# A change to a kernel

A Trainium2 kernel in raw Bass. Each change is traced through the code before it is run; then its result is given, and at the end why.

## The inputs

From the reference program:

~~~python
kernel_name = 'mk_recurrent_d2_jaxref_r8_6eb784'
~~~

The reference program's inputs, by name, type and shape:

~~~text
L0_attn_x: float32 [4, 256, 256]
L0_attn_W_qkv: float32 [768, 256]
L0_attn_W_out: float32 [256, 256]
L0_ffn_lut: float32 [16]
L0_ffn_gate_idx: int32 [688, 256]
L0_ffn_up_idx: int32 [688, 256]
L0_ffn_down_idx: int32 [256, 688]
L1_attn_Wq: float32 [256, 256]
L1_attn_Wk: float32 [256, 256]
L1_attn_Wv: float32 [256, 256]
L1_attn_Wo: float32 [256, 256]
L1_ffn_gate_w: float32 [64, 256]
L1_ffn_w_gate: float32 [64, 176, 256]
L1_ffn_w_up: float32 [64, 176, 256]
L1_ffn_w_down: float32 [64, 256, 176]
L1_ffn_sh_gate: float32 [352, 256]
L1_ffn_sh_up: float32 [352, 256]
L1_ffn_sh_down: float32 [256, 352]
~~~

## The kernel

This version passes the check below.

~~~python
from contextlib import ExitStack
import concourse.bass as bass
from concourse import mybir
P = 128
F32 = mybir.dt.float32
BF16 = mybir.dt.bfloat16
I32 = mybir.dt.int32
U32 = mybir.dt.uint32
ALU = mybir.AluOpType
ACT = mybir.ActivationFunctionType
AX = mybir.AxisListType
B, S, D = 4, 256, 256
N = B * S
NT = N // P
DC = D // P
HALF = 512
NH = N // HALF
HEAD0 = 16
OUT0_SCALE = HEAD0 ** -0.5
ATT_EPS = 1e-9
LN_EPS = 1e-5
INTER = 688
LUT = 16
FT = -(-INTER // P)
QKV_ORDER = [2, 3, 0, 1, 4, 5]
HEAD1 = 8
E = 64
TOPK = 6
CAP = 2 * (-(-N * TOPK // E))
F = 176
FS = 352
FST = -(-FS // P)
ROW = D + 2
FA = 112
FC = F - FA
REST = CAP - P
PAIRS = E // 2
UNROLL = 4
TURNS = PAIRS // UNROLL
REGION = N + P
REGIONS = 4
FAR = 65536.0
def fsize(t):
    return min(P, INTER - t * P)
def fssize(t):
    return min(P, FS - t * P)
def program(nc, x_d, wqkv_d, wout_d, lut_d, gidx_d, uidx_d, didx_d, wq_d, wk_d, wv_d, wo_d,
            gate_d, wgu_d, wda_d, wdc_d, shg_d, shu_d, shd_d, out_d, stage=2):
    ctx = ExitStack()
    with ctx:
        def sb(name, shape, dt=F32):
            return ctx.enter_context(nc.sbuf_tensor(name, shape, dt))
        def sem(name):
            return ctx.enter_context(nc.semaphore(name))
        ps = ctx.enter_context(nc.psum_tensor("ps", [P, 8, 512], F32))
        x_sb = sb("x_sb", [P, NT, D])
        xT = sb("xT", [P, DC, N])
        stats = sb("stats", [P, NT, 6])
        mv = sb("mv", [P, NT, 2])
        rstd = sb("rstd", [P, NT])
        R = sb("R", [P, 12900])
        gu_idx = R[:, 0:2752].bitcast(I32).rearrange("p (g c o) -> p g c o", g=2, c=DC)
        didx = R[:, 2752:4288].bitcast(I32).rearrange("p (f o) -> p f o", f=FT)
        onehot0 = R[:, 4288:5056].bitcast(BF16).rearrange("p (b n) -> p b n", b=2)
        bidx = R[:, 5056:6432].bitcast(BF16).rearrange("p (g c o) -> p g c o", g=2, c=DC)
        dterm = R[:, 6432:6432 + 2 * FT * D].rearrange("p (b f o) -> p b f o", b=2, f=FT)
        xn0 = R[:, 9504:9504 + NT * D].rearrange("p (t d) -> p t d", t=NT)
        rows = R[:, 0:NT * TOPK * ROW].rearrange("p (t k r) -> p t k r", t=NT, k=TOPK)
        A = sb("A", [P, 8704])
        q_sb = A[:, 0:2048].rearrange("p (c n) -> p c n", c=DC)
        k_sb = A[:, 2048:4096].rearrange("p (c n) -> p c n", c=DC)
        kv_sb = A[:, 4096:6144].rearrange("p (c n) -> p c n", c=DC)
        kc_sb = A[:, 6144:8192].rearrange("p (c n) -> p c n", c=DC)
        mixed = A[:, 0:2048].rearrange("p (t d) -> p t d", t=NT)
        shared = A[:, 2048:4096].rearrange("p (t d) -> p t d", t=NT)
        scores = A[:, 4096:4608].rearrange("p (t e) -> p t e", t=NT)
        place = A[:, 4608:5120].rearrange("p (t e) -> p t e", t=NT)
        chosen = A[:, 5120:5376].bitcast(BF16).rearrange("p (t e) -> p t e", t=NT)
        onehot = A[:, 5376:6912].bitcast(BF16).rearrange("p (t k e) -> p t k e", t=NT, k=TOPK)
        picked = A[:, 6912:8448].rearrange("p (t k e) -> p t k e", t=NT // 2, k=TOPK)
        xe = A[:, 4096:4096 + 2 * 3 * ROW].rearrange("p (b j r) -> p b j r", b=2, j=3)
        xeT = A[:, 5644:5644 + 2 * 768].rearrange("p (b c n) -> p b c n", b=2, c=DC)
        ha = A[:, 7180:7180 + 768].rearrange("p (b n) -> p b n", b=2)
        H = sb("H", [P, 6144])
        wqkv = H[:, 0:1536].rearrange("p (c m) -> p c m", c=DC)
        h0 = H[:, :].rearrange("p (f n) -> p f n", f=FT)
        qk = H[:, 0:4096].rearrange("p (t n) -> p t n", t=NT)
        vT = H[:, 4096:6144].rearrange("p (c n) -> p c n", c=DC)
        h1 = H[:, 0:FST * N].rearrange("p (f n) -> p f n", f=FST)
        hc = H[:, 4096:4096 + 768].rearrange("p (b n) -> p b n", b=2)
        W = sb("W", [P, 4288])
        wgu0 = W[:, 0:2752].rearrange("p (g c o) -> p g c o", g=2, c=DC)
        wd0 = W[:, 2752:4288].rearrange("p (f o) -> p f o", f=FT)
        wqk = W[:, 0:1024].rearrange("p (c m) -> p c m", c=DC)
        wv = W[:, 1024:1536].rearrange("p (c m) -> p c m", c=DC)
        wo = W[:, 1536:2048].rearrange("p (c m) -> p c m", c=DC)
        shg = W[:, 2048:2752].rearrange("p (c m) -> p c m", c=DC)
        shu = W[:, 2752:3456].rearrange("p (c m) -> p c m", c=DC)
        shd = W[:, 3456:4224].rearrange("p (f m) -> p f m", f=FST)
        wout = sb("wout", [P, DC, D])
        L = sb("L", [P, 4096])
        keep = L[:, 0:1024]
        silu0 = L[:, 1024:2048].rearrange("p (b n) -> p b n", b=2)
        gate0 = L[:, 2048:2560].rearrange("p (b n) -> p b n", b=2)
        attn = L[:, 0:2048].rearrange("p (b c n) -> p b c n", b=B, c=DC)
        vmix = L[:, 2048:3072].rearrange("p (b c n) -> p b c n", b=2, c=DC)
        silu1 = L[:, 3072:4096].rearrange("p (b n) -> p b n", b=2)
        ye = L[:, 0:1536].rearrange("p (b j d) -> p b j d", b=2, j=3)
        sa = L[:, 1536:2304].rearrange("p (b n) -> p b n", b=2)
        sc = L[:, 2304:3072].rearrange("p (b n) -> p b n", b=2)
        ring = sb("ring", [P, UNROLL, 2 * DC * 2 * F + 4 * D])
        rgu = [ring[:, u, 0:2 * DC * 2 * F].rearrange("p (e c m) -> p e c m", e=2, c=DC) for u in range(UNROLL)]
        rda = [ring[:, u, 1408:1920].rearrange("p (e d) -> p e d", e=2) for u in range(UNROLL)]
        rdc = [ring[:, u, 1920:2432].rearrange("p (e d) -> p e d", e=2) for u in range(UNROLL)]
        sums = R[:, 0:REGIONS * NT * D].rearrange("p (g t d) -> p g t d", g=REGIONS, t=NT)
        zeros = sb("zeros", [P, 2 * ROW])
        gatew = sb("gatew", [P, DC, E])
        before = sb("before", [P, P], BF16)
        ones = sb("ones", [P, P], BF16)
        ie = sb("ie", [P, E])
        first_slot = sb("first_slot", [P, E])
        token = sb("token", [P, NT])
        spare = sb("spare", [P, 1])
        region = sb("region", [P, 3])
        peak = sb("peak", [P, NT])
        total = sb("total", [P, NT])
        top = sb("top", [P, NT, 8])
        top_i = sb("top_i", [P, NT, 8], U32)
        top_f = sb("top_f", [P, NT, TOPK])
        addr = sb("addr", [P, NT, TOPK])
        addr_u = sb("addr_u", [P, NT * TOPK], U32)
        amax = sb("amax", [P, B, DC])
        asum = sb("asum", [P, B, DC])
        target = sb("target", [P, UNROLL, 3], U32)
        weight = sb("weight", [P, 2, 3])
        lut = sb("lut", [P, LUT])
        ident = sb("ident", [P, P])
        s_xin = [sem(f"s_xin{t}") for t in range(NT // 2)]
        s_wqkv = sem("s_wqkv")
        s_wout = sem("s_wout")
        s_lut = sem("s_lut")
        s_gidx = [sem("s_gidx"), sem("s_uidx")]
        s_didx = sem("s_didx")
        s_pool = sem("s_pool")
        s_ident = sem("s_ident")
        s_keep = sem("s_keep")
        s_pad = sem("s_pad")
        s_dve = sem("s_dve")
        s_stat = sem("s_stat")
        s_root = sem("s_root")
        s_xn = sem("s_xn")
        s_tr = sem("s_tr")
        s_xTa = sem("s_xTa")
        s_xTb = sem("s_xTb")
        s_qkv = sem("s_qkv")
        s_neg = sem("s_neg")
        s_e = sem("s_e")
        s_kv = sem("s_kv")
        s_att = sem("s_att")
        s_dec = sem("s_dec")
        s_dact = sem("s_dact")
        s_gu = sem("s_gu")
        s_sg = sem("s_sg")
        s_h = sem("s_h")
        s_o = sem("s_o")
        s_g = sem("s_g")
        s_x1 = sem("s_x1")
        s_zero = sem("s_zero")
        s_fill = sem("s_fill")
        s_cst1 = sem("s_cst1")
        s_gatew = sem("s_gatew")
        s_w1a = sem("s_w1a")
        s_w1b = sem("s_w1b")
        s_xn1 = sem("s_xn1")
        s_rows = sem("s_rows")
        s_log = sem("s_log")
        s_sub = sem("s_sub")
        s_exp = sem("s_exp")
        s_mask = sem("s_mask")
        s_pos = sem("s_pos")
        s_addr = sem("s_addr")
        s_scat = sem("s_scat")
        s_job = sem("s_job")
        s_fa = sem("s_fa")
        s_fd = sem("s_fd")
        s_nmax = sem("s_nmax")
        s_at = sem("s_at")
        s_gu1 = sem("s_gu1")
        s_sg1 = sem("s_sg1")
        s_h1 = sem("s_h1")
        s_we = [sem(f"s_we{u}") for u in range(UNROLL)]
        s_xe = [sem(f"s_xe{b}") for b in range(2)]
        s_te = sem("s_te")
        s_te0 = sem("s_te0")
        s_te1 = sem("s_te1")
        s_meta = sem("s_meta")
        s_gue = sem("s_gue")
        s_se = sem("s_se")
        s_he = sem("s_he")
        s_de = sem("s_de")
        s_ya = sem("s_ya")
        s_yd = sem("s_yd")
        s_add = [sem(f"s_add{j}") for j in range(3)]
        s_go = sem("s_go")
        s_added = sem("s_added")
        s_sum = [sem(f"s_sum{hf}") for hf in range(NH)]
        s_fin = sem("s_fin")
        s_gate1 = sem("s_gate1")
        s_res = sem("s_res")
        s_out = sem("s_out")
        x_t = x_d.rearrange("b (t p) d -> p (b t) d", p=P)
        out_t = out_d.rearrange("b (t p) d -> p (b t) d", p=P)
        SPLIT = 3
        CUT = [(0, SPLIT * P), (SPLIT * P, INTER)]
        GU = [(f, hf) for f in range(FT) for hf in range(NH)]
        half = [slice(hf * HALF, (hf + 1) * HALF) for hf in range(NH)]
        TH = NT // NH
        JOBS = ([("qk", t) for t in range(NT)] + [("v", i) for i in range(DC * NH)] + [("score", b) for b in range(B)]
                + [("vmix", b) for b in range(B)] + [("mixed", b) for b in range(B)] + [("shared", b) for b in range(B)])
        BY_DVE = ("vmix",)
        def bank_free(eng, j):
            if j >= 4:
                by_dve = JOBS[j - 4][0] in BY_DVE
                n = sum((kind in BY_DVE) == by_dve for kind, _ in JOBS[:j - 3])
                eng.wait_ge(s_fd if by_dve else s_fa, n)
        GU1 = [(f, hf) for f in range(FST) for hf in range(NH)]
        slots = nc.dram_tensor("slots", (E * CAP, ROW), F32, kind="Internal").ap()
        sums_d = nc.dram_tensor("sums", (REGIONS * REGION, D), F32, kind="Internal").ap()
        slots_p = slots.rearrange("(q e s) r -> q s e r", e=2, s=CAP)
        SCAT = NT * TOPK
        block = ctx.enter_context(nc.Block())
        def turns(eng, body):
            with eng.Fori(0, TURNS - 1) as i:
                body(i * UNROLL, i, False)
            body((TURNS - 1) * UNROLL, TURNS - 1, True)
        def linker(eng, s):
            n = [0]
            def link(ins):
                n[0] += 1
                ins.then_inc(s, 1)
                eng.wait_ge(s, n[0])
            return link
        @block.sync
        def _(sp):
            for t in range(0, NT, 2):
                sp.dma_start(x_sb[:, t:t + 2], x_t[:, t:t + 2]).then_inc(s_xin[t // 2], 16)
            sp.dma_start(gu_idx[:, 0], gidx_d.rearrange("(c p) o -> p c o", p=P)).then_inc(s_gidx[0], 16)
            sp.dma_start(wqkv, wqkv_d.rearrange("(c p) m -> p c m", p=P)).then_inc(s_wqkv, 16)
            sp.dma_start(gu_idx[:, 1], uidx_d.rearrange("(c p) o -> p c o", p=P)).then_inc(s_gidx[1], 16)
            sp.dma_start(didx[:, 0:FT - 1],
                         didx_d[0:(FT - 1) * P].rearrange("(f p) o -> p f o", p=P)).then_inc(s_didx, 16)
            sp.wait_ge(s_pad, 1)
            sp.dma_start(didx[0:fsize(FT - 1), FT - 1], didx_d[(FT - 1) * P:INTER]).then_inc(s_didx, 16)
            sp.dma_start(wout[:], wout_d.rearrange("(c p) m -> p c m", p=P)).then_inc(s_wout, 16)
            if stage == 0:
                sp.wait_ge(s_x1, NT)
                sp.dma_start(out_t, x_sb[:]).then_inc(s_out, 16)
                sp.wait_ge(s_out, 16)
                return
            sp.wait_ge(s_zero, 1)
            RP = E * CAP // P
            sp.dma_start(slots.rearrange("(p a b) r -> p a (b r)", p=P, b=2),
                         zeros[:].unsqueeze(1).broadcast_to((P, RP // 2, 2 * ROW))).then_inc(s_fill, 16)
            SR = REGIONS * REGION // P
            sp.dma_start(sums_d.rearrange("(p a b) r -> p a (b r)", p=P, b=2),
                         zeros[:, 0:2 * D].unsqueeze(1).broadcast_to((P, SR // 2, 2 * D))).then_inc(s_fill, 16)
            sp.dma_start(gatew[:], gate_d.rearrange("(c p) m -> p c m", p=P)).then_inc(s_gatew, 16)
            def load_weights(q, u):
                sp.dma_start(rgu[u], wgu_d[q]).then_inc(s_we[u], 16)
                sp.dma_start(rda[u][0:FA], wda_d[q]).then_inc(s_we[u], 16)
                sp.dma_start(rdc[u][0:FC], wdc_d[q]).then_inc(s_we[u], 16)
            def load_slots(q, b):
                sp.dma_start(xe[:, b, 0:3:2], slots_p[q, 0:P]).then_inc(s_xe[b], 16)
                for e in range(2):
                    sp.dma_start(xe[e * REST:(e + 1) * REST, b, 1], slots_p[q, P:CAP, e]).then_inc(s_xe[b], 16)
            for u in range(UNROLL):
                load_weights(u, u)
            sp.wait_ge(s_gu, len(GU))
            sp.dma_start(wqk[:, :, 0:D], wq_d.rearrange("(c p) m -> p c m", p=P)).then_inc(s_w1a, 16)
            sp.dma_start(wqk[:, :, D:2 * D], wk_d.rearrange("(c p) m -> p c m", p=P)).then_inc(s_w1a, 16)
            sp.dma_start(wv, wv_d.rearrange("(c p) m -> p c m", p=P)).then_inc(s_w1a, 16)
            sp.dma_start(wo, wo_d.rearrange("(c p) m -> p c m", p=P)).then_inc(s_w1a, 16)
            sp.dma_start(shg, shg_d.rearrange("(c p) m -> p c m", p=P)).then_inc(s_w1a, 16)
            sp.wait_ge(s_o, NT)
            sp.dma_start(shu, shu_d.rearrange("(c p) m -> p c m", p=P)).then_inc(s_w1b, 16)
            sp.dma_start(shd[:, 0:FST - 1], shd_d[0:(FST - 1) * P].rearrange("(f p) m -> p f m", p=P)).then_inc(s_w1b, 16)
            sp.dma_start(shd[0:fssize(FST - 1), FST - 1], shd_d[(FST - 1) * P:FS]).then_inc(s_w1b, 16)
            sp.wait_ge(s_scat, 16 * SCAT)
            for b in range(2):
                load_slots(b, b)
            def body(q, turn, last):
                for u in range(UNROLL):
                    if u < UNROLL - 2 or not last:
                        sp.wait_ge(s_te, q + (u + 1))
                        sp.wait_ge(s_meta, q + (u + 1))
                        load_slots(q + (u + 2), u % 2)
                    if not last:
                        sp.wait_ge(s_de, q + (u + 1))
                        load_weights(q + (u + UNROLL), u)
            turns(sp, body)
            for j in range(3):
                sp.wait_ge(s_add[j], 16 * PAIRS)
            sums_t = sums_d.rearrange("(g a p) d -> p g a d", p=P, g=REGIONS)
            for hf in range(NH):
                for g in range(REGIONS):
                    sp.dma_start(sums[:, g, hf * TH:(hf + 1) * TH],
                                 sums_t[:, g, 1 + hf * TH:1 + (hf + 1) * TH]).then_inc(s_sum[hf], 16)
            for hf in range(NH):
                sp.wait_ge(s_res, hf + 1)
                sp.dma_start(out_t[:, hf * TH:(hf + 1) * TH], x_sb[:, hf * TH:(hf + 1) * TH]).then_inc(s_out, 16)
            sp.wait_ge(s_out, 16 * NH)
        @block.gpsimd
        def _(pool):
            link = linker(pool, s_pool)
            link(pool.memset(ident[:], 0.0))
            pool.affine_select(out=ident[:], in_=ident[:], compare_op=ALU.not_equal, fill=1.0, base=0,
                               pattern=[[-1, P]], channel_multiplier=1).then_inc(s_ident, 1)
            pool.memset(didx[:, FT - 1], 0).then_inc(s_pad, 1)
            link(pool.memset(keep, 1.0))
            pool.memset(keep.rearrange("p (b s) -> p b s", b=B)[:, :, 0:1], 0.0).then_inc(s_keep, 1)
            if stage:
                pool.memset(zeros[:], 0.0).then_inc(s_zero, 1)
                link(pool.memset(before[:], 1.0))
                pool.affine_select(out=before[:], in_=before[:], compare_op=ALU.is_gt, fill=0.0, base=0,
                                   pattern=[[1, P]], channel_multiplier=-1)
                pool.memset(ones[:], 1.0)
                pool.iota(ie[:], pattern=[[1, E]], base=0, channel_multiplier=0, allow_small_or_imprecise_dtypes=True)
                pool.iota(first_slot[:], pattern=[[CAP, E]], base=0, channel_multiplier=0,
                          allow_small_or_imprecise_dtypes=True)
                pool.iota(token[:], pattern=[[P, NT]], base=P, channel_multiplier=1, allow_small_or_imprecise_dtypes=True)
                pool.iota(spare[:], pattern=[[0, 1]], base=0, channel_multiplier=1, allow_small_or_imprecise_dtypes=True)
                for j, g in enumerate((0, 1, 3)):
                    ins = pool.memset(region[:, j:j + 1], float(g * REGION))
                link(ins)
                pool.memset(region[REST:P, 1:2], float(2 * REGION)).then_inc(s_cst1, 1)
                pool.wait_ge(s_cst1, 1)
            pool.wait_ge(s_lut, 16)
            pool.wait_ge(s_didx, 32)
            link(pool.tensor_scalar(wd0, didx, 0.0, lut[:, 0:1], ALU.is_equal, ALU.mult))
            for k in range(1, LUT):
                link(pool.tensor_scalar(dterm[:, k % 2], didx, float(k), lut[:, k:k + 1], ALU.is_equal, ALU.mult))
                ins = pool.tensor_tensor(wd0, wd0, dterm[:, k % 2], ALU.add)
                if k < LUT - 1:
                    link(ins)
                else:
                    ins.then_inc(s_dact, 1)
            if not stage:
                return
            pool.wait_ge(s_fill, 32)
            for t in range(NT):
                pool.wait_ge(s_rows, t + 1)
                if t % TH == 0:
                    pool.wait_ge(s_addr, t // TH + 1)
                for k in range(TOPK):
                    n = t * TOPK + k
                    pool.indirect_dma_start(
                        out=slots, out_offset=bass.IndirectOffsetOnAxis(ap=addr_u[:, n:n + 1], axis=0),
                        in_=rows[:, t, k], in_offset=None, bounds_check=E * CAP - 1, oob_is_err=False
                    ).then_inc(s_scat, 16)
            def body(q, turn, last):
                for u in range(UNROLL):
                    for j in (0, 2, 1):
                        if j != 1:
                            pool.wait_ge(s_ya, 2 * q + (2 * u + 1 + j // 2))
                        else:
                            pool.wait_ge(s_yd, q + (u + 1))
                        pool.wait_ge(s_add[j], 16 * q + 16 * u)
                        pool.sem_inc(s_go)
                        pool.indirect_dma_start(
                            out=sums_d, out_offset=bass.IndirectOffsetOnAxis(ap=target[:, u, j:j + 1], axis=0),
                            in_=ye[:, u % 2, j], in_offset=None, compute_op=ALU.add,
                            engine_sem=s_added if j == 1 else None).then_inc(s_add[j], 16)
            turns(pool, body)
        @block.scalar
        def _(act):
            act.dma_start(lut[:], lut_d.rearrange("(a l) -> a l", a=1).broadcast_to((P, LUT))).then_inc(s_lut, 16)
            act.wait_ge(s_stat, 1)
            act.activation(rstd[:], rstd[:], ACT.Sqrt).then_inc(s_root, 1)
            for hf in range(NH):
                act.wait_ge(s_tr, TH * (hf + 1))
                act.copy(xT[:, 1, half[hf]], ps[:, 2 + hf]).then_inc(s_xTb, 1)
            for i in range(2 * DC * NH):
                c, hf = i // NH % DC, i % NH
                relu, exp = ((k_sb, kv_sb), (q_sb, kc_sb))[i // (DC * NH)]
                act.wait_ge(s_qkv, i + 1)
                act.activation(exp[:, c, half[hf]], ps[:, 4 + i % 4], ACT.Relu, scale=-1.0).then_inc(s_neg, 1)
                act.wait_ge(s_neg, i + 1)
                act.activation(exp[:, c, half[hf]], exp[:, c, half[hf]], ACT.Exp, scale=-1.0)
                act.activation(relu[:, c, half[hf]], ps[:, 4 + i % 4], ACT.Relu).then_inc(s_e, 1)
            for j, (f, hf) in enumerate(GU):
                m = fsize(f)
                act.wait_ge(s_gu, j + 1)
                if j >= 2:
                    act.wait_ge(s_h, j - 1)
                act.activation(silu0[0:m, j % 2], ps[0:m, 2 * (j % 2)], ACT.Silu).then_inc(s_sg, 1)
            for t in range(NT):
                act.wait_ge(s_o, t + 1)
                if t >= 2:
                    act.wait_ge(s_x1, t - 1)
                act.activation(gate0[:, t % 2], ps[:, 4 + t % 4, D:2 * D], ACT.Silu).then_inc(s_g, 1)
            if not stage:
                return
            act.wait_ge(s_stat, 2)
            act.activation(rstd[:], rstd[:], ACT.Sqrt).then_inc(s_root, 1)
            for hf in range(NH):
                act.wait_ge(s_tr, NT + TH * (hf + 1))
                act.copy(xT[:, 1, half[hf]], ps[:, 2 + hf]).then_inc(s_xTb, 1)
            act.wait_ge(s_sub, 1)
            act.activation(scores, scores, ACT.Exp).then_inc(s_exp, 1)
            def take(j, out):
                act.wait_ge(s_job, j + 1)
                act.copy(out, ps[:, j % 4]).then_inc(s_fa, 1)
            for j, (kind, n) in enumerate(JOBS):
                if kind == "qk":
                    take(j, qk[:, n])
                    act.copy(rows[:, n, 1:TOPK, 0:D],
                             rows[:, n, 0:1, 0:D].broadcast_to((P, TOPK - 1, D))).then_inc(s_rows, 1)
                elif kind == "v":
                    take(j, vT[:, n // NH, half[n % NH]])
                elif kind == "score":
                    act.wait_ge(s_nmax, n + 1)
                    for c in range(DC):
                        ins = act.activation(attn[:, n, c], ps[:, j % 4, c * S:(c + 1) * S], ACT.Exp,
                                             bias=amax[:, n, c:c + 1], scale=HEAD1 ** -0.5, accum_out=asum[:, n, c:c + 1])
                    ins.then_inc(s_fa, 1)
                    if n == B - 1:
                        for i, (f, hf) in enumerate(GU1):
                            m = fssize(f)
                            act.wait_ge(s_gu1, i + 1)
                            if i >= 2:
                                act.wait_ge(s_h1, i - 1)
                            act.activation(silu1[0:m, i % 2], ps[0:m, 4 + 2 * (i % 2)], ACT.Silu).then_inc(s_sg1, 1)
                elif kind in ("mixed", "shared"):
                    out = mixed if kind == "mixed" else shared
                    take(j, out[:, 2 * n:2 * n + 2].rearrange("p t d -> p (t d)"))
            def take_slots(b, n):
                act.wait_ge(s_te, n)
                act.copy(xeT[:, b, 0], ps[:, 0, 0:384]).then_inc(s_te0, 1)
            take_slots(0, 1)
            def body(q, turn, last):
                for u in range(UNROLL):
                    b = u % 2
                    for e in range(2):
                        act.wait_ge(s_gue, 2 * q + (2 * u + e + 1))
                        cols = slice(e * CAP, (e + 1) * CAP)
                        act.activation(sa[0:FA, b, cols], ps[0:FA, 2 + 2 * e, 0:CAP], ACT.Silu)
                        act.activation(sc[0:FC, b, cols], ps[0:FC, 3 + 2 * e, 0:CAP], ACT.Silu).then_inc(s_se, 1)
                    if u < UNROLL - 1 or not last:
                        take_slots(1 - b, q + (u + 2))
                    act.wait_ge(s_de, q + (u + 1))
                    for i, j in enumerate((0, 2)):
                        act.wait_ge(s_added, q + u)
                        act.activation(ye[:, b, j], ps[:, 6, i * D:(i + 1) * D], ACT.Copy,
                                       scale=weight[:, b, j:j + 1]).then_inc(s_ya, 1)
            turns(act, body)
            for hf in range(NH):
                act.wait_ge(s_fin, hf + 1)
                v = sums[:, 0, hf * TH:(hf + 1) * TH]
                act.activation(v, v, ACT.Silu).then_inc(s_gate1, 1)
        @block.tensor
        def _(pe):
            def transposes(xn, ready):
                for t in range(NT):
                    pe.wait_ge(ready, t + 1)
                    for c in range(DC):
                        mm = pe.transpose(ps[:, 2 * c + t // TH, (t % TH) * P:(t % TH + 1) * P],
                                          xn(t)[:, c * P:(c + 1) * P], ident[:])
                    mm.then_inc(s_tr, 1)
            pe.wait_ge(s_ident, 1)
            transposes(lambda t: xn0[:, t], s_xn)
            pe.wait_ge(s_wqkv, 16)
            for i in range(3 * DC * NH):
                m, hf = QKV_ORDER[i // NH], i % NH
                pe.wait_ge(s_xTa, hf + 1)
                pe.wait_ge(s_xTb, hf + 1)
                if i >= 4:
                    pe.wait_ge(s_e, i - 3)
                for c in range(DC):
                    mm = pe.matmul(ps[:, 4 + i % 4], wqkv[:, c, m * P:(m + 1) * P], xT[:, c, half[hf]],
                                   start=c == 0, stop=c == DC - 1)
                mm.then_inc(s_qkv, 1)
            for j, (f, hf) in enumerate(GU):
                m = fsize(f)
                pe.wait_ge(s_dec, 1 if f < SPLIT else 2)
                if j >= 2:
                    pe.wait_ge(s_h, j - 1)
                for g in range(2):
                    for c in range(DC):
                        mm = pe.matmul(ps[0:m, 2 * (j % 2) + g], wgu0[:, g, c, f * P:f * P + m],
                                       xT[:, c, half[hf]], start=c == 0, stop=c == DC - 1)
                mm.then_inc(s_gu, 1)
            pe.wait_ge(s_wout, 16)
            pe.wait_ge(s_dact, 1)
            pe.wait_ge(s_att, DC)
            pe.wait_ge(s_h, len(GU))
            for t in range(NT):
                if t >= 4:
                    pe.wait_ge(s_x1, t - 3)
                tok = slice(t * P, (t + 1) * P)
                for c in range(DC):
                    pe.matmul(ps[:, 4 + t % 4, 0:D], kv_sb[:, c, tok], wout[:, c], start=c == 0, stop=c == DC - 1)
                for f in range(FT):
                    m = fsize(f)
                    mm = pe.matmul(ps[:, 4 + t % 4, D:2 * D], h0[0:m, f, tok], wd0[0:m, f],
                                   start=f == 0, stop=f == FT - 1)
                mm.then_inc(s_o, 1)
            if not stage:
                return
            transposes(lambda t: rows[:, t, 0], s_xn1)
            pe.wait_ge(s_gatew, 16)
            for t in range(NT):
                if t % TH == 0:
                    pe.wait_ge(s_xTa, NH + t // TH + 1)
                    pe.wait_ge(s_xTb, NH + t // TH + 1)
                for c in range(DC):
                    mm = pe.matmul(ps[:, 4, t * E:(t + 1) * E], xT[:, c, t * P:(t + 1) * P], gatew[:, c],
                                   start=c == 0, stop=c == DC - 1)
            mm.then_inc(s_log, 1)
            pe.wait_ge(s_w1a, 16 * 5)
            for j, (kind, n) in enumerate(JOBS):
                bank = ps[:, j % 4]
                bank_free(pe, j)
                if kind == "qk":
                    for c in range(DC):
                        mm = pe.matmul(bank, xT[:, c, n * P:(n + 1) * P], wqk[:, c], start=c == 0, stop=c == DC - 1)
                elif kind == "v":
                    if n == 0:
                        pe.wait_ge(s_mask, 1)
                        pe.wait_ge(s_cst1, 1)
                        pe.matmul(ps[:, 5], before[:], chosen.rearrange("p t e -> p (t e)"), start=True, stop=False)
                        for t in range(NT - 1):
                            mm2 = pe.matmul(ps[:, 5, (t + 1) * E:], ones[:],
                                            chosen[:, t:t + 1].broadcast_to((P, NT - 1 - t, E)),
                                            start=False, stop=t == NT - 2)
                        mm2.then_inc(s_pos, 1)
                    m, hf = n // NH, n % NH
                    for c in range(DC):
                        mm = pe.matmul(bank, wv[:, c, m * P:(m + 1) * P], xT[:, c, half[hf]], start=c == 0, stop=c == DC - 1)
                elif kind == "score":
                    if n == 0:
                        pe.wait_ge(s_fa, NT)
                    for m in range(DC):
                        for c in range(DC):
                            t = n * DC + c
                            mm = pe.matmul(bank[:, m * S:(m + 1) * S], qk[:, t, m * P:(m + 1) * P], qk[:, t, D:2 * D],
                                           start=c == 0, stop=c == DC - 1)
                elif kind == "vmix":
                    if n == 0:
                        pe.wait_ge(s_w1b, 16 * 3)
                        pe.wait_ge(s_addr, NH)
                        for i, (f, hf) in enumerate(GU1):
                            m = fssize(f)
                            if i >= 2:
                                pe.wait_ge(s_h1, i - 1)
                            for g, w in enumerate((shg, shu)):
                                for c in range(DC):
                                    mm3 = pe.matmul(ps[0:m, 4 + 2 * (i % 2) + g], w[:, c, f * P:f * P + m],
                                                    xT[:, c, half[hf]], start=c == 0, stop=c == DC - 1)
                            mm3.then_inc(s_gu1, 1)
                    pe.wait_ge(s_at, n + 1)
                    for m in range(DC):
                        for c in range(DC):
                            mm = pe.matmul(bank[:, m * D:(m + 1) * D], attn[:, n, c, m * P:(m + 1) * P], wo[:, c],
                                           start=c == 0, stop=c == DC - 1)
                elif kind == "mixed":
                    pe.wait_ge(s_fd, n + 1)
                    for i in range(2):
                        t = 2 * n + i
                        for c in range(DC):
                            mm = pe.matmul(bank[:, i * D:(i + 1) * D], vT[:, c, t * P:(t + 1) * P], vmix[:, n % 2, c],
                                           start=c == 0, stop=c == DC - 1)
                else:
                    pe.wait_ge(s_h1, len(GU1))
                    for i in range(2):
                        t = 2 * n + i
                        for f in range(FST):
                            m = fssize(f)
                            mm = pe.matmul(bank[:, i * D:(i + 1) * D], h1[0:m, f, t * P:(t + 1) * P], shd[0:m, f],
                                           start=f == 0, stop=f == FST - 1)
                mm.then_inc(s_job, 1)
            def transpose_slots(b, uses):
                pe.wait_ge(s_xe[b], 48 * uses)
                for j in range(3):
                    for c in range(DC):
                        mm = pe.transpose(ps[:, c, j * P:(j + 1) * P], xe[:, b, j, c * P:(c + 1) * P], ident[:])
                mm.then_inc(s_te, 1)
            pe.wait_ge(s_fa, sum(kind not in BY_DVE for kind, _ in JOBS))
            transpose_slots(0, 1)
            def body(q, turn, last):
                for u in range(UNROLL):
                    b = u % 2
                    pe.wait_ge(s_te0, q + (u + 1))
                    pe.wait_ge(s_te1, q + (u + 1))
                    pe.wait_ge(s_we[u], 48 * turn + 48)
                    for e in range(2):
                        tok = slice(e * CAP, (e + 1) * CAP)
                        for out, lo, m in ((ps[0:FA, 2 + 2 * e, 0:CAP], 0, FA),
                                           (ps[0:FA, 2 + 2 * e, CAP:2 * CAP], FA, FA),
                                           (ps[:, 3 + 2 * e, 0:CAP], 2 * FA, 2 * FC)):
                            for c in range(DC):
                                mm = pe.matmul(out, rgu[u][:, e, c, lo:lo + m], xeT[:, b, c, tok],
                                               start=c == 0, stop=c == DC - 1)
                        mm.then_inc(s_gue, 1)
                    if u < UNROLL - 1 or not last:
                        transpose_slots(1 - b, 2 * turn + ((u + 1) // 2 + 1))
                    pe.wait_ge(s_ya, 2 * q + 2 * u)
                    pe.wait_ge(s_yd, q + u)
                    for out, lo, m, e in ((ps[:, 6, 0:D], 0, P, 0), (ps[0:REST, 7, 0:D], P, REST, 0),
                                          (ps[REST:P, 7, 0:D], CAP, REST, 1), (ps[:, 6, D:2 * D], 2 * P, P, 1)):
                        pe.wait_ge(s_he, 2 * q + (2 * u + e + 1))
                        pe.matmul(out, ha[0:FA, b, lo:lo + m], rda[u][0:FA, e], start=True, stop=False)
                        mm = pe.matmul(out, hc[0:FC, b, lo:lo + m], rdc[u][0:FC, e], start=False, stop=True)
                    mm.then_inc(s_de, 1)
            turns(pe, body)
        @block.vector
        def _(dve):
            link = linker(dve, s_dve)
            def layernorm(layer, ready, write):
                for t in range(NT):
                    if ready is not None:
                        dve.wait_ge(ready[t // 2], 16)
                    ins = dve.bn_stats(stats[:, t], x_sb[:, t])
                link(ins)
                for t in range(NT):
                    ins = dve.bn_aggr(mv[:, t], stats[:, t])
                link(ins)
                dve.tensor_scalar(rstd[:], mv[:, :, 1], LN_EPS, None, ALU.add).then_inc(s_stat, 1)
                dve.wait_ge(s_root, layer + 1)
                link(dve.reciprocal(rstd[:], rstd[:]))
                for t in range(NT):
                    write(t)
            layernorm(0, s_xin, lambda t: dve.tensor_scalar(
                xn0[:, t], x_sb[:, t], mv[:, t, 0:1], rstd[:, t:t + 1], ALU.subtract, ALU.mult).then_inc(s_xn, 1))
            for hf in range(NH):
                dve.wait_ge(s_tr, TH * (hf + 1))
                dve.tensor_copy(xT[:, 0, half[hf]], ps[:, hf]).then_inc(s_xTa, 1)
            def inner(j):
                f, hf = GU[j]
                m = fsize(f)
                dve.wait_ge(s_sg, j + 1)
                dve.tensor_tensor(h0[0:m, f, half[hf]], ps[0:m, 2 * (j % 2) + 1], silu0[0:m, j % 2],
                                  ALU.mult).then_inc(s_h, 1)
            def look_up(g, cut, between):
                lo, hi = cut
                w = hi - lo
                idx = bidx[:, g, :, lo:hi]
                acc = wgu0[:, g, :, lo:hi]
                def mask(k):
                    return onehot0[:, k % 2, 0:DC * w].rearrange("p (c o) -> p c o", c=DC)
                link(dve.tensor_copy(idx, gu_idx[:, g, :, lo:hi]))
                dve.tensor_scalar(acc, idx, 0.0, lut[:, 0:1], ALU.is_equal, ALU.mult)
                link(dve.tensor_scalar(mask(1), idx, 1.0, None, ALU.is_equal))
                for k in range(1, LUT):
                    if k + 1 < LUT:
                        dve.tensor_scalar(mask(k + 1), idx, float(k + 1), None, ALU.is_equal)
                    ins = dve.scalar_tensor_tensor(acc, mask(k), lut[:, k:k + 1], acc, ALU.mult, ALU.add)
                    if k < LUT - 1:
                        link(ins)
                    if k in between:
                        inner(between[k])
                return ins
            dve.wait_ge(s_lut, 16)
            for g in range(2):
                dve.wait_ge(s_gidx[g], 16)
                ins = look_up(g, CUT[0], {})
            ins.then_inc(s_dec, 1)
            first = NH * SPLIT
            look_up(0, CUT[1], {5: 0, 10: 1, 14: 2})
            look_up(1, CUT[1], {5: 3, 10: 4, 14: 5}).then_inc(s_dec, 1)
            todo = list(range(first, len(GU)))
            dve.wait_ge(s_e, 2 * DC * NH)
            for relu, exp in ((k_sb, kv_sb), (q_sb, kc_sb)):
                for c in range(DC):
                    link(dve.tensor_scalar(exp[:, c], exp[:, c], 1.0, -1.0, ALU.min, ALU.add))
                    link(dve.scalar_tensor_tensor(relu[:, c], exp[:, c], 1.0, relu[:, c], ALU.add, ALU.add))
                inner(todo.pop(0))
            for c in range(DC):
                for hf in range(NH):
                    i = 2 * DC * NH + c * NH + hf
                    dve.wait_ge(s_qkv, i + 1)
                    ins = dve.tensor_tensor(kv_sb[:, c, half[hf]], ps[:, 4 + i % 4], k_sb[:, c, half[hf]], ALU.mult)
                link(ins)
                if c == 0:
                    dve.wait_ge(s_keep, 1)
                dve.tensor_tensor_scan(kc_sb[:, c], keep, k_sb[:, c], 0.0, ALU.mult, ALU.add)
                link(dve.tensor_tensor_scan(kv_sb[:, c], keep, kv_sb[:, c], 0.0, ALU.mult, ALU.add))
                inner(todo.pop(0))
                dve.tensor_tensor(kv_sb[:, c], kv_sb[:, c], q_sb[:, c], ALU.mult)
                link(dve.tensor_tensor(kc_sb[:, c], kc_sb[:, c], q_sb[:, c], ALU.mult))
                link(dve.tensor_scalar(kc_sb[:, c], kc_sb[:, c], ATT_EPS, None, ALU.add))
                link(dve.reciprocal(kc_sb[:, c], kc_sb[:, c]))
                dve.tensor_tensor(kv_sb[:, c], kv_sb[:, c], kc_sb[:, c], ALU.mult).then_inc(s_att, 1)
            for j in todo:
                inner(j)
            for t in range(NT):
                dve.wait_ge(s_g, t + 1)
                link(dve.scalar_tensor_tensor(gate0[:, t % 2], ps[:, 4 + t % 4, 0:D], OUT0_SCALE, gate0[:, t % 2],
                                              ALU.mult, ALU.mult))
                dve.tensor_tensor(x_sb[:, t], x_sb[:, t], gate0[:, t % 2], ALU.add).then_inc(s_x1, 1)
            if not stage:
                return
            dve.wait_ge(s_x1, NT)
            dve.wait_ge(s_dact, 1)
            layernorm(1, None, lambda t: dve.tensor_scalar(
                rows[:, t, 0, 0:D], x_sb[:, t], mv[:, t, 0:1], rstd[:, t:t + 1],
                ALU.subtract, ALU.mult).then_inc(s_xn1, 1))
            for hf in range(NH):
                dve.wait_ge(s_tr, NT + TH * (hf + 1))
                dve.tensor_copy(xT[:, 0, half[hf]], ps[:, hf]).then_inc(s_xTa, 1)
            dve.wait_ge(s_log, 1)
            logits = ps[:, 4].rearrange("p (t e) -> p t e", t=NT)
            link(dve.tensor_reduce(peak[:], logits, AX.X, ALU.max))
            dve.tensor_tensor(scores, logits, peak[:].unsqueeze(2).broadcast_to((P, NT, E)), ALU.subtract).then_inc(s_sub, 1)
            dve.wait_ge(s_exp, 1)
            link(dve.tensor_reduce(total[:], scores, AX.X, ALU.add))
            link(dve.reciprocal(total[:], total[:]))
            link(dve.tensor_tensor(scores, scores, total[:].unsqueeze(2).broadcast_to((P, NT, E)), ALU.mult))
            for t in range(NT):
                ins = dve.max(top[:, t], scores[:, t])
            link(ins)
            for t in range(NT):
                ins = dve.max_index(top_i[:, t], top[:, t], scores[:, t])
            link(ins)
            link(dve.tensor_copy(top_f[:], top_i[:, :, 0:TOPK]))
            dve.wait_ge(s_cst1, 1)
            link(dve.tensor_tensor(onehot.rearrange("p t k e -> p (t k) e"),
                                   ie[:].unsqueeze(1).broadcast_to((P, SCAT, E)),
                                   top_f[:].rearrange("p t k -> p (t k)").unsqueeze(2).broadcast_to((P, SCAT, E)),
                                   ALU.is_equal))
            with nc.allow_low_precision(reason="0 or 1"):
                dve.tensor_reduce(chosen, onehot.rearrange("p t k e -> p t e k"), AX.X, ALU.add).then_inc(s_mask, 1)
            link(dve.tensor_reduce(total[:], top[:, :, 0:TOPK], AX.X, ALU.add))
            link(dve.tensor_scalar(total[:], total[:], 1e-20, None, ALU.add))
            link(dve.reciprocal(total[:], total[:]))
            dve.tensor_tensor(rows[:, :, :, D + 1], top[:, :, 0:TOPK],
                              total[:].unsqueeze(2).broadcast_to((P, NT, TOPK)), ALU.mult)
            dve.tensor_copy(rows[:, :, :, D], token[:].unsqueeze(2).broadcast_to((P, NT, TOPK)))
            dve.wait_ge(s_pos, 1)
            pos = ps[:, 5].rearrange("p (t e) -> p t e", t=NT)
            link(dve.tensor_scalar(place, pos, float(CAP), FAR, ALU.is_ge, ALU.mult))
            link(dve.tensor_tensor(place, place, pos, ALU.add))
            link(dve.tensor_tensor(place, place, first_slot[:].unsqueeze(1).broadcast_to((P, NT, E)), ALU.add))
            for hf in range(NH):
                ts = slice(hf * TH, (hf + 1) * TH)
                for t in range(TH):
                    ins = dve.tensor_tensor(picked[:, t], onehot[:, hf * TH + t],
                                            place[:, hf * TH + t].unsqueeze(1).broadcast_to((P, TOPK, E)), ALU.mult)
                link(ins)
                link(dve.tensor_reduce(addr[:, ts], picked, AX.X, ALU.add))
                dve.tensor_copy(addr_u[:, hf * TH * TOPK:(hf + 1) * TH * TOPK],
                                addr[:, ts].rearrange("p t k -> p (t k)")).then_inc(s_addr, 1)
            first_score = JOBS.index(("score", 0))
            for n in range(B):
                j = first_score + n
                dve.wait_ge(s_job, j + 1)
                link(dve.tensor_reduce(amax[:, n], ps[:, j % 4].rearrange("p (c f) -> p c f", c=DC), AX.X, ALU.max))
                dve.tensor_scalar(amax[:, n], amax[:, n], -HEAD1 ** -0.5, None, ALU.mult).then_inc(s_nmax, 1)
            for n in range(B):
                dve.wait_ge(s_fa, first_score + n + 1)
                link(dve.reciprocal(asum[:, n], asum[:, n]))
                for c in range(DC):
                    ins = dve.tensor_scalar(attn[:, n, c], attn[:, n, c], asum[:, n, c:c + 1], None, ALU.mult)
                ins.then_inc(s_at, 1)
            for i, (f, hf) in enumerate(GU1):
                m = fssize(f)
                dve.wait_ge(s_sg1, i + 1)
                dve.tensor_tensor(h1[0:m, f, half[hf]], ps[0:m, 5 + 2 * (i % 2)], silu1[0:m, i % 2],
                                  ALU.mult).then_inc(s_h1, 1)
            first_mix = JOBS.index(("vmix", 0))
            for n in range(B):
                j = first_mix + n
                dve.wait_ge(s_job, j + 1)
                if n >= 2:
                    dve.wait_ge(s_job, JOBS.index(("mixed", n - 2)) + 1)
                dve.tensor_copy(vmix[:, n % 2].rearrange("p c d -> p (c d)"), ps[:, j % 4]).then_inc(s_fd, 1)
            def take_slots(u, uses, n):
                b = u % 2
                dve.wait_ge(s_xe[b], 48 * uses)
                dve.scalar_tensor_tensor(target[:, u], xe[:, b, :, D], spare[:, 0:1], region[:], ALU.max, ALU.add)
                dve.tensor_copy(weight[:, b], xe[:, b, :, D + 1]).then_inc(s_meta, 1)
                dve.wait_ge(s_te, n)
                dve.tensor_copy(xeT[:, b, 1], ps[:, 1, 0:384]).then_inc(s_te1, 1)
            take_slots(0, 1, 1)
            def body(q, turn, last):
                for u in range(UNROLL):
                    b = u % 2
                    for e in range(2):
                        cols = slice(e * CAP, (e + 1) * CAP)
                        dve.wait_ge(s_se, 2 * q + (2 * u + e + 1))
                        dve.tensor_tensor(ha[0:FA, b, cols], ps[0:FA, 2 + 2 * e, CAP:2 * CAP], sa[0:FA, b, cols], ALU.mult)
                        dve.tensor_tensor(hc[0:FC, b, cols], ps[FC:2 * FC, 3 + 2 * e, 0:CAP], sc[0:FC, b, cols],
                                          ALU.mult).then_inc(s_he, 1)
                    if u < UNROLL - 1 or not last:
                        dve.wait_ge(s_added, q + u)
                        take_slots((u + 1) % UNROLL, 2 * turn + ((u + 1) // 2 + 1), q + (u + 2))
                    dve.wait_ge(s_de, q + (u + 1))
                    dve.wait_ge(s_added, q + u)
                    dve.tensor_scalar(ye[:, b, 1], ps[:, 7, 0:D], weight[:, b, 1:2], None, ALU.mult).then_inc(s_yd, 1)
            turns(dve, body)
            for hf in range(NH):
                ts = slice(hf * TH, (hf + 1) * TH)
                dve.wait_ge(s_sum[hf], 16 * REGIONS)
                dve.tensor_tensor(sums[:, 0, ts], sums[:, 0, ts], sums[:, 1, ts], ALU.add)
                link(dve.tensor_tensor(sums[:, 2, ts], sums[:, 2, ts], sums[:, 3, ts], ALU.add))
                link(dve.tensor_tensor(sums[:, 0, ts], sums[:, 0, ts], sums[:, 2, ts], ALU.add))
                dve.tensor_tensor(sums[:, 0, ts], sums[:, 0, ts], shared[:, ts], ALU.add).then_inc(s_fin, 1)
            for hf in range(NH):
                ts = slice(hf * TH, (hf + 1) * TH)
                dve.wait_ge(s_gate1, hf + 1)
                link(dve.tensor_tensor(sums[:, 0, ts], sums[:, 0, ts], mixed[:, ts], ALU.mult))
                dve.tensor_tensor(x_sb[:, ts], x_sb[:, ts], sums[:, 0, ts], ALU.add).then_inc(s_res, 1)
def kernel(**inputs):
    import numpy as np
    import concourse.bacc as bacc
    from concourse.bass_utils import run_bass_kernel_spmd as run
    def T(name):
        return np.asarray(inputs[name]).swapaxes(-1, -2)
    PR, CH = PAIRS, DC
    wg, wu, wd = T("L1_ffn_w_gate"), T("L1_ffn_w_up"), T("L1_ffn_w_down")
    wgu = np.concatenate([wg[..., :FA], wu[..., :FA], wg[..., FA:], wu[..., FA:]], axis=-1)
    wgu = wgu.reshape(PR, 2, CH, P, 2 * F).transpose(0, 3, 1, 2, 4)
    wd = wd.reshape(PR, 2, F, D).transpose(0, 2, 1, 3)
    arrays = {
        "x": inputs["L0_attn_x"], "wqkv": T("L0_attn_W_qkv"), "wout": T("L0_attn_W_out"),
        "lut": inputs["L0_ffn_lut"], "gidx": T("L0_ffn_gate_idx"), "uidx": T("L0_ffn_up_idx"),
        "didx": T("L0_ffn_down_idx"), "wq": inputs["L1_attn_Wq"], "wk": inputs["L1_attn_Wk"],
        "wv": inputs["L1_attn_Wv"], "wo": inputs["L1_attn_Wo"], "gate": T("L1_ffn_gate_w"),
        "wgu": wgu, "wda": wd[:, :FA], "wdc": wd[:, FA:],
        "shg": T("L1_ffn_sh_gate"), "shu": T("L1_ffn_sh_up"), "shd": T("L1_ffn_sh_down"),
    }
    arrays = {n: np.ascontiguousarray(a) for n, a in arrays.items()}
    nc = bacc.Bacc("TRN2", target_bir_lowering=False, num_devices=1)
    args = [nc.dram_tensor(f"in_{n}", a.shape, mybir.dt.from_np(a.dtype), kind="ExternalInput").ap()
            for n, a in arrays.items()]
    out = nc.dram_tensor("out", (B, S, D), F32, kind="ExternalOutput").ap()
    program(nc, *args, out, stage=STAGE)
    r = run(nc, [{f"in_{n}": a for n, a in arrays.items()}], core_ids=[0])
    return r.results[0]["out"]
STAGE = 1
~~~

## The check

Each version is built for the chip and then run in the instruction-level simulator with its race detector on. The run must end, and the outputs must be finite and agree with the reference within bounds. A version can fail by a data race, a semaphore race, a deadlock, NaN or inf, wrong values, a read of memory that it has not written, or a refusal by the build. The simulator fills memory that was never written with NaN and refuses most reads of bytes that still belong to an earlier tile.

## Change 1, to the kernel above

~~~diff
--- before.py
+++ after.py
@@ -132,7 +132,7 @@
         amax = sb("amax", [P, B, DC])
         asum = sb("asum", [P, B, DC])
         target = sb("target", [P, UNROLL, 3], U32)
-        weight = sb("weight", [P, 2, 3])
+        weight = sb("weight", [P, UNROLL, 3])
         lut = sb("lut", [P, LUT])
         ident = sb("ident", [P, P])
         s_xin = [sem(f"s_xin{t}") for t in range(NT // 2)]
@@ -361,15 +361,17 @@
                 for u in range(UNROLL):
                     for j in (0, 2, 1):
                         if j != 1:
-                            pool.wait_ge(s_ya, 2 * q + (2 * u + 1 + j // 2))
+                            pool.wait_ge(s_ya, 2 * q + (2 * u + 2 + j // 2))
                         else:
-                            pool.wait_ge(s_yd, q + (u + 1))
-                        pool.wait_ge(s_add[j], 16 * q + 16 * u)
+                            pool.wait_ge(s_yd, q + (u + 2))
                         pool.sem_inc(s_go)
                         pool.indirect_dma_start(
                             out=sums_d, out_offset=bass.IndirectOffsetOnAxis(ap=target[:, u, j:j + 1], axis=0),
-                            in_=ye[:, u % 2, j], in_offset=None, compute_op=ALU.add,
-                            engine_sem=s_added if j == 1 else None).then_inc(s_add[j], 16)
+                            in_=ye[:, u % 2, j], in_offset=None, compute_op=ALU.add).then_inc(s_add[j], 16)
+                    for j in range(3):
+                        pool.wait_ge(s_add[j], 16 * q + 16 * (u + 1))
+                    pool.sem_inc(s_added)
+            pool.sem_inc(s_added, 2)
             turns(pool, body)
         @block.scalar
         def _(act):
@@ -449,9 +451,10 @@
                         take_slots(1 - b, q + (u + 2))
                     act.wait_ge(s_de, q + (u + 1))
                     for i, j in enumerate((0, 2)):
-                        act.wait_ge(s_added, q + u)
+                        act.wait_ge(s_added, q + (u + 1))
                         act.activation(ye[:, b, j], ps[:, 6, i * D:(i + 1) * D], ACT.Copy,
-                                       scale=weight[:, b, j:j + 1]).then_inc(s_ya, 1)
+                                       scale=weight[:, u, j:j + 1]).then_inc(s_ya, 1)
+            act.sem_inc(s_ya)
             turns(act, body)
             for hf in range(NH):
                 act.wait_ge(s_fin, hf + 1)
@@ -603,8 +606,8 @@
                         mm.then_inc(s_gue, 1)
                     if u < UNROLL - 1 or not last:
                         transpose_slots(1 - b, 2 * turn + ((u + 1) // 2 + 1))
-                    pe.wait_ge(s_ya, 2 * q + 2 * u)
-                    pe.wait_ge(s_yd, q + u)
+                    pe.wait_ge(s_ya, 2 * q + (2 * u + 1))
+                    pe.wait_ge(s_yd, q + (u + 1))
                     for out, lo, m, e in ((ps[:, 6, 0:D], 0, P, 0), (ps[0:REST, 7, 0:D], P, REST, 0),
                                           (ps[REST:P, 7, 0:D], CAP, REST, 1), (ps[:, 6, D:2 * D], 2 * P, P, 1)):
                         pe.wait_ge(s_he, 2 * q + (2 * u + e + 1))
@@ -777,7 +780,7 @@
                 b = u % 2
                 dve.wait_ge(s_xe[b], 48 * uses)
                 dve.scalar_tensor_tensor(target[:, u], xe[:, b, :, D], spare[:, 0:1], region[:], ALU.max, ALU.add)
-                dve.tensor_copy(weight[:, b], xe[:, b, :, D + 1]).then_inc(s_meta, 1)
+                dve.tensor_copy(weight[:, u], xe[:, b, :, D + 1]).then_inc(s_meta, 1)
                 dve.wait_ge(s_te, n)
                 dve.tensor_copy(xeT[:, b, 1], ps[:, 1, 0:384]).then_inc(s_te1, 1)
             take_slots(0, 1, 1)
@@ -791,11 +794,12 @@
                         dve.tensor_tensor(hc[0:FC, b, cols], ps[FC:2 * FC, 3 + 2 * e, 0:CAP], sc[0:FC, b, cols],
                                           ALU.mult).then_inc(s_he, 1)
                     if u < UNROLL - 1 or not last:
-                        dve.wait_ge(s_added, q + u)
+                        dve.wait_ge(s_added, q + (u + 1))
                         take_slots((u + 1) % UNROLL, 2 * turn + ((u + 1) // 2 + 1), q + (u + 2))
                     dve.wait_ge(s_de, q + (u + 1))
-                    dve.wait_ge(s_added, q + u)
-                    dve.tensor_scalar(ye[:, b, 1], ps[:, 7, 0:D], weight[:, b, 1:2], None, ALU.mult).then_inc(s_yd, 1)
+                    dve.wait_ge(s_added, q + (u + 1))
+                    dve.tensor_scalar(ye[:, b, 1], ps[:, 7, 0:D], weight[:, u, 1:2], None, ALU.mult).then_inc(s_yd, 1)
+            dve.sem_inc(s_yd)
             turns(dve, body)
             for hf in range(NH):
                 ts = slice(hf * TH, (hf + 1) * TH)
~~~

### Trace

1. Inventory.
 - `weight` grows from `[P, 2, 3]` to `[P, UNROLL, 3]`.
 - Pool body: the `s_ya` and `s_yd` thresholds rise by one. The `s_add[j]` wait before each accumulate goes, and so does `engine_sem=s_added`. After the three accumulates come three `s_add` waits and `pool.sem_inc(s_added)`. Before the loop comes `pool.sem_inc(s_added, 2)`.
 - Scalar: the `s_added` wait becomes `q + (u + 1)`, the scale reads `weight[:, u, ...]`, and `act.sem_inc(s_ya)` precedes the loop.
 - Tensor: the `s_ya` and `s_yd` waits before banks 6 and 7 rise by one.
 - Vector `take_slots`: writes `weight[:, u]`.
 - Vector body: both `s_added` waits rise by one, the read is `weight[:, u, 1:2]`, and `dve.sem_inc(s_yd)` precedes the loop.
 Below, n = q + u is the pair number, 0 to 31.

2. Space. Bytes per partition: `x_sb` and `xT` 16384, `R` 51600, `A` 34816, `H` 24576, `W` 17152, `wout` 2048, `L` 16384, `ring` 38912, `zeros` 2064, and the remaining small tensors about 3.8 KB. The total is about 207.7 KB, against about 212,800 bytes. The growth is 24 bytes, so it fits.

3. Do the raised `s_ya` thresholds still name the right activation? With the initial increment, k completed activations give 1 + k. For j = 0 of pair n, 2n + 1 activations are needed, so 2n + 2; the code has `2 * q + (2 * u + 2 + 0)`. For j = 2 it is 2n + 3, meaning 2n + 2 activations. At n = 0 the values are 2 and 3; at n = 13, 28 and 29; at n = 31, 64 and 65, where the final value is 1 + 64 = 65. All can be reached and none is early.

4. `s_yd`: 1 + (n + 1) after the write of pair n. Pool waits `q + (u + 2)` = n + 2, which is exact. At n = 31 it asks for 33, and 1 + 32 = 33.

5. The tensor engine waits `s_ya` >= 2n + 1 (2n activations, pairs 0..n-1 drained from bank 6) and `s_yd` >= n + 1 (bank 7 drained). At n = 0 both need 1, supplied only by the seeds. Could a seed sit behind something that needs the tensor engine's down projection? `act.sem_inc(s_ya)` comes after `take_slots(0, 1)`, which needs `s_te` >= 1 from `transpose_slots(0, 1)`, issued before the tensor engine's loop. `dve.sem_inc(s_yd)` comes after `take_slots(0, 1, 1)`, which needs `s_xe[0]` at 48 and `s_te` at 1. Neither needs `s_de`, so no cycle forms.

6. Could a seed be confused with a real increment, or fire too early to mean anything? A sequencer increment by itself is not a completion signal for earlier engine work. Here the `s_ya` and `s_yd` seeds each replace what was a wait for zero, so they carry no claim about earlier data. The first activation with `s_ya` follows `act.wait_ge(s_de, 1)`, and `s_de` follows the tensor engine's waits on both seeds. Hence the seed always precedes the first real increment, for `s_ya` and `s_yd` alike. No ambiguous increment arises.

7. `s_added`: seed 2, then one per finished pair, so after pair m it is m + 3. A wait for n + 1 on pair n therefore needs pairs 0..n-2 finished. At n = 0 and 1 the seed suffices. At n = 2 the value 3 needs pair 0; at n = 31 the value 32 needs pair 29. `ye[:, b]` alternates by two, so its prior user is pair n-2: exactly covered.

8. Does that increment really mean landed? `pool.sem_inc(s_added)` follows `pool.wait_ge(s_add[j], 16 * q + 16 * (u + 1))` for all three j. The Trainium skill's DMA page states that only the full 16 per transfer means all data has landed. Each `s_add[j]` receives one accumulate per pair, with the previous one fully waited for, so partial counts of two transfers cannot mix. At n = 0 the threshold is 16, at n = 31 it is 512. The increment stands behind sequencer waits on its own queue, with no engine work to outrun.

9. Removed wait `s_add[j] >= 16n` before issue: it kept two accumulates into one region apart. The preceding pair's closing wait already requires 16n on all three semaphores, and at n = 0 the old wait was for zero. The same page warns that overlapping accumulates to the same bytes lose additions. Within a pair, j = 0 and 2 go to regions 0 and 3, and j = 1 to 1 and 2, by `region`. No shared rows remain in flight.

10. `target[:, (n+1) % 4]` is rewritten by the vector engine during pair n after `s_added` >= n + 1, so pairs up to n-2 are finished. That slot's former user is n-3: finished. For n = 3, slot 0 is rewritten after 4, meaning pairs 0 and 1 are done. The expression covers the wrap across a turn because q advances by 4 and `(u + 1) % UNROLL` returns to 0.

11. `weight[:, u]`: pair n is written by `take_slots` called with slot n % 4, and read by both engines with their own u = n % 4. Rewriting for n + 1 displaces pair n-3, whose accumulates are complete and so whose scalar and vector reads were waited for. Does the scalar read see the write? The writer precedes the vector `s_te1` copy; the tensor engine waits `s_te1` >= n + 1 before `s_gue` and `s_de`, which the scalar engine waits on. The vector engine's own read also stands behind `s_de`. The first slots 0 to 3 are each written before their first read.

12. Circular waits in steady state? The scalar and vector engines on pair n need Pool done with n-2, which needs their own writes of n-2, two iterations back. The vector engine's `take_slots` of n + 1 needs the same. The tensor engine needs drains of n-1. Sync still waits `s_te`, `s_meta` and `s_de` only. Everything points backwards.

13. Builder form: `sem_inc` already exists on Pool in `pool.sem_inc(s_go)`; the two-argument form and its use on the scalar and vector engines are not shown elsewhere, a small residual doubt. `engine_sem` was already `None` for j = 0 and 2. After the loop, sync waits 16 * 32 on each `s_add`, which still arrives.

14. Weighing: every shifted threshold matches its seed, double buffering stays exact, and the accumulates are more serial than before. The riskiest new access is the scalar write of `ye[:, b, j]` while pair n-2 might still be read; `act.wait_ge(s_added, q + (u + 1))` together with Pool's three completion waits closes it. A pass is forecast, with the `sem_inc` forms as the remaining doubt.

Verdict before the run: it passes the check (chance of passing: 86 in 100).

### Result

The version passed the check.

## Why change 1 passed

A near version failed with a data race:

~~~text
RaceCondition: Single-core race (core 0)
WRITE(weight) without proper synchronization with prior op READ(weight) which is DVE instruction #323, but this WRITE is only synchronized with DVE instructions through #322.
Prior Instruction I-2389 : DVE TensorScalarPtr wait:S[s_added]>=R[DVE_tmp_2371] out=[dt.float32@L_set+256:[[4096, 128], [1, 256]]] in=[dt.float32@ps_set+3584:[[4096, 128], [1, 256]], dt.float32@weight_set+1:[[6, 128], [1, 1]]] op0=AluOpType.mult reverse0=False op1=AluOpType.bypass reverse1=False apply_transpose=False is_tensor_scalar_addr=False is_scalar_tensor_tensor=False is_tensor_tensor_scan=False negate_second_output=False  update:S[s_yd]++1
[cut]
~~~

From that version to this one:

~~~diff
--- before.py
+++ after.py
@@ -133,5 +133,5 @@
         asum = sb("asum", [P, B, DC])
         target = sb("target", [P, UNROLL, 3], U32)
-        weight = sb("weight", [P, 2, 3])
+        weight = sb("weight", [P, UNROLL, 3])
         lut = sb("lut", [P, LUT])
         ident = sb("ident", [P, P])
@@ -454,5 +454,5 @@
                         act.wait_ge(s_added, q + (u + 1))
                         act.activation(ye[:, b, j], ps[:, 6, i * D:(i + 1) * D], ACT.Copy,
-                                       scale=weight[:, b, j:j + 1]).then_inc(s_ya, 1)
+                                       scale=weight[:, u, j:j + 1]).then_inc(s_ya, 1)
             act.sem_inc(s_ya)
             turns(act, body)
@@ -781,5 +781,5 @@
                 dve.wait_ge(s_xe[b], 48 * uses)
                 dve.scalar_tensor_tensor(target[:, u], xe[:, b, :, D], spare[:, 0:1], region[:], ALU.max, ALU.add)
-                dve.tensor_copy(weight[:, b], xe[:, b, :, D + 1]).then_inc(s_meta, 1)
+                dve.tensor_copy(weight[:, u], xe[:, b, :, D + 1]).then_inc(s_meta, 1)
                 dve.wait_ge(s_te, n)
                 dve.tensor_copy(xeT[:, b, 1], ps[:, 1, 0:384]).then_inc(s_te1, 1)
@@ -799,5 +799,5 @@
                     dve.wait_ge(s_de, q + (u + 1))
                     dve.wait_ge(s_added, q + (u + 1))
-                    dve.tensor_scalar(ye[:, b, 1], ps[:, 7, 0:D], weight[:, b, 1:2], None, ALU.mult).then_inc(s_yd, 1)
+                    dve.tensor_scalar(ye[:, b, 1], ps[:, 7, 0:D], weight[:, u, 1:2], None, ALU.mult).then_inc(s_yd, 1)
             dve.sem_inc(s_yd)
             turns(dve, body)
~~~

The place most likely to break was the reuse of `weight`. The change lets the vector engine rewrite it after `dve.wait_ge(s_added, q + (u + 1))`. With the seed of 2 and one increment per finished pair, on pair n this proves only pairs up to n-2 complete. `take_slots` then writes the weights of pair n+1.

With `weight[:, b]`, pair n+1 shares its slot with pair n-1, whose reads that wait does not cover. The near version's message shows this: the `WRITE(weight)` is unordered with the earlier `tensor_scalar` that reads `weight_set+1` (column `1:2` of slot 0 in a six-element row) and increments `s_yd`. Both run on the vector engine, so queue order did not count as ordering; the Vector page likewise says program order alone does not make a same-engine read-after-write safe, though this pair is write-after-read.

With `weight[:, u]` and `UNROLL = 4`, pair n+1 displaces pair n-3. Pool increments `s_added` for that pair only after its `s_add` waits, which follow its `s_ya` and `s_yd` waits, so both engines' reads are done. In the kernel before the change, `s_added` had no seed, and `q + u` on pair n covered pair n-1, which protected two slots.

The trace in hindsight. The forecast was right. Step 11 decided it: "Rewriting for n + 1 displaces pair n-3", complete by the wait that step 7 counted as pairs 0..n-2. That is the fault of the near version, seen from its closed side. Recounted, steps 3, 4, 7 and 8 hold: final `s_ya` 65, `s_yd` 33, and `s_added` 32 on pair 31 needing pair 29. Step 9's region assignment agrees with `region` and its memset. Step 2's small tensors were estimated, not listed, but the build took them. The pass settles the doubt of step 13 over `act.sem_inc`, `dve.sem_inc` and the two-argument form for the build and simulator; a run on the chip is not run.

To carry over. When a seeded semaphore lets a loop run one more pair ahead, recount for every buffer rewritten behind that wait which earlier pair it proves finished, and compare that with the buffer's slot count, even when reader and writer share the vector engine.
